# A change to a kernel

A Trainium2 kernel in Tile. Each change is traced through the code before it is run; then its result is given, and at the end why.

## The inputs

From the reference program:

~~~python
kernel_name = 'mk_gnn_resnorm_d2_gnn_r16_8ba629'
~~~

The reference program's inputs, by name, type and shape:

~~~text
x: float32 [6250, 64]
src: int32 [200000]
dst: int32 [200000]
edge_attr_16: float32 [200000, 16]
L0_gnn_W_l1: float32 [128, 64]
L0_gnn_b_l1: float32 [128]
L0_gnn_W_r1: float32 [128, 64]
L0_gnn_W_l2: float32 [64, 128]
L0_gnn_b_l2: float32 [64]
L0_gnn_W_r2: float32 [64, 128]
L1_gnn_W0: float32 [64, 144]
L1_gnn_b0: float32 [64]
L1_gnn_W1: float32 [64, 144]
L1_gnn_b1: float32 [64]
L1_gnn_W2: float32 [64, 144]
L1_gnn_b2: float32 [64]
L1_gnn_g0: float32 [64]
L1_gnn_be0: float32 [64]
L1_gnn_g1: float32 [64]
L1_gnn_be1: float32 [64]
~~~

## The kernel

This version passes the check below. Parts that the changes do not touch are left out, as marked.

~~~python
import math
from contextlib import ExitStack
import numpy as np
import concourse.bass as bass
import concourse.tile as tile
from concourse import mybir
from concourse.masks import make_identity
from concourse._compat import with_exitstack
F32 = mybir.dt.float32
F16 = mybir.dt.float16
BF16 = mybir.dt.bfloat16
F8 = mybir.dt.float8e3
I32 = mybir.dt.int32
# ... lines 14 to 16 left out
PSUM = bass.MemoryType.PSUM
DRAM = bass.MemoryType.DRAM
P = 128
TW = 512
SHIFT = 9
LATER = float(TW)
# ... lines 23 to 25 left out
def general_path(ctx: ExitStack, tc: tile.TileContext, x, src, dst, ea, W_l1, b_l1, W_r1, W_l2, b_l2, W_r2,
               W0, b0, W1, b1, W2, b2, g0, be0, g1, be1, out):
    nc = tc.nc
    N, D = x.shape
    E, EC = ea.shape
    H1 = W_l1.shape[0]
    NB = -(-N // P)
    NPAD = NB * P
    NT = -(-N // TW)
    LASTB = N - (NB - 1) * P
    EXT = EC + 1
    NCH = E // P
    TAIL = E - NCH * P
    GC = 22
    NG = NCH // GC
    assert NG * GC == NCH and GC % 2 == 0 and 0 < TAIL <= P and NB % NGRP == 0
    SPARE = NT * NPAD * TW
    NEL = SPARE + 2 * P
    def tw(j):
        return min(TW, NPAD - j * TW)
    dram = ctx.enter_context(tc.tile_pool(name="dram", bufs=1, space=DRAM))
    adj = dram.tile([NEL, 1], F32, name="adj")
    adj_v = adj[0:SPARE, :].rearrange("(j i p w) o -> j p i (w o)", j=NT, p=P, w=TW)
    const = ctx.enter_context(tc.tile_pool(name="const", bufs=1))
# ... lines 50 to 52 left out
    cnt = const.tile([D, NPAD], F32, name="cnt")
# ... lines 54 to 67 left out
    with tc.tile_pool(name="wload", bufs=2) as wp, tc.tile_pool(name="wps", bufs=2, space=PSUM) as wps:
        def transposed(to, of):
            p = wps.tile([P, P], F32, name="wtr")
            k, m = of.shape
            nc.tensor.transpose(p[:m, :k], of, ident[:k, :k])
            nc.vector.tensor_copy(to, p[:m, :k])
        for to, w in ((wl1T, W_l1), (wr1T, W_r1), (wl2T, W_l2), (wr2T, W_r2)):
            t = wp.tile(list(w.shape), F32, name=f"w_{w.shape[0]}")
            nc.scalar.dma_start(t, w)
            transposed(to, t)
        for n, (w, b) in enumerate(((W0, b0), (W1, b1), (W2, b2))):
# ... lines 79 to 87 left out
        for n, (g, be) in enumerate(((g0, be0), (g1, be1))):
# ... lines 89 to 92 left out
    with tc.tile_pool(name="edge", bufs=1) as ep, tc.tile_pool(name="ework", bufs=3) as ew, \
            tc.tile_pool(name="eps1", bufs=1, space=PSUM) as ps1, \
            tc.tile_pool(name="eps2", bufs=3, space=PSUM) as ps2:
        NC1 = NCH + 1
        ids = {}
        with tc.tile_pool(name="prep", bufs=1) as pp:
            ints = {}
            for nm, a in (("dst", dst), ("src", src)):
                t = pp.tile([P, NC1], I32, name=nm + "_i")
# ... lines 102 to 105 left out
                ids[nm] = ep.tile([P, NC1], F32, name=nm + "_f")
                nc.vector.tensor_copy(ids[nm], t)
            for nm, v, op in (("lo", P - 1, ALU.bitwise_and), ("hi", 7, ALU.logical_shift_right)):
                t = pp.tile([P, NC1], I32, name="part", bufs=2)
                nc.vector.tensor_single_scalar(t, ints["dst"], v, op)
                ids[nm] = ep.tile([P, NC1], F32, name=nm + "_f")
                nc.vector.tensor_copy(ids[nm], t)
            where = ep.tile([P, NC1], I32, name="where")
            t = pp.tile([P, NC1], I32, name="part", bufs=2)
            row = pp.tile([P, NC1], F32, name="row")
            nc.vector.tensor_single_scalar(t, ints["dst"], SHIFT, ALU.logical_shift_right)
            nc.vector.tensor_copy(row, t)
            nc.vector.scalar_tensor_tensor(row, row, float(NPAD), ids["src"], ALU.mult, ALU.add)
            nc.vector.tensor_copy(t, row)
            nc.vector.tensor_single_scalar(where, t, SHIFT, ALU.logical_shift_left)
            t = pp.tile([P, NC1], I32, name="part", bufs=2)
            nc.vector.tensor_single_scalar(t, ints["dst"], TW - 1, ALU.bitwise_and)
            nc.vector.tensor_tensor(where, where, t, ALU.bitwise_or)
        ZW = NPAD
        with tc.tile_pool(name="zero", bufs=1) as zp:
            zero = zp.tile([P, ZW], F32, name="zero")
            nc.gpsimd.memset(zero, 0.0)
            tile_el = NPAD * TW
            for j in range(NT):
                eng = nc.sync if j % 2 == 0 else nc.scalar
                if tw(j) == TW:
                    flat = adj[j * tile_el : (j + 1) * tile_el, :].rearrange("(k p w) o -> k p (w o)", p=P, w=ZW)
                    for k in range(tile_el // (P * ZW)):
                        eng.dma_start(flat[k], zero)
                else:
                    w = tw(j)
                    eng.dma_start(adj_v[j, :, :, 0:w],
                                  zero[:, : NB * w].rearrange("p (i w) -> p i w", w=w))
            nc.sync.dma_start(adj[SPARE:, :].rearrange("(p k) o -> p (k o)", p=P), zero[:, 0:2])
        spare = ep.tile([P, GC], I32, name="spare")
        nc.gpsimd.iota(spare, pattern=[[0, GC // 2], [P, 2]], base=SPARE, channel_multiplier=1)
        order = ep.tile([P, 2, 2 * P], F32, name="order")
        nc.gpsimd.memset(order, 1.0)
        for k in range(2):
            nc.gpsimd.affine_select(out=order[:, k, :], in_=order[:, k, :], compare_op=ALU.is_ge, fill=LATER,
                                    base=-k * P, pattern=[[1, 2 * P]], channel_multiplier=-1)
        iota_lo = ep.tile([P, P], F32, name="iota_lo")
        nc.gpsimd.iota(iota_lo, pattern=[[1, P]], base=0, channel_multiplier=0,
# ... lines 149 to 155 left out
        after = mybir.DependencyInfo(mybir.DependencyClass.Sync, mybir.DependencyReason.DATA)
        def attributes(attr, c, n):
            lo = ew.tile([P, P], F32, name="lo")
            nc.vector.tensor_scalar(lo[:n], iota_lo[:n], ids["lo"][:n, c : c + 1], None, ALU.is_equal)
            rhs = ew.tile([P, NB, EXT], F32, name="rhs")
            hi = ids["hi"][:n, c : c + 1]
            nc.vector.tensor_scalar(rhs[:n, :, EC], iota_lo[:n, :NB], hi, None, ALU.is_equal)
            nc.vector.scalar_tensor_tensor(
                rhs[:n, :, :EC], iota_hi[:n, :NB].unsqueeze(2).to_broadcast([n, NB, EC]), hi,
                attr.unsqueeze(1).to_broadcast([n, NB, EC]), ALU.is_equal, ALU.mult)
            for s, (h0, h1) in enumerate(((0, HA), (HA, NB))):
# ... lines 167 to 169 left out
        def equal_edges(acc, col, c, k, n):
            rows = ps2.tile([P, 2, 2, P], F32, name="rows")
            for s, nm in enumerate(("dst", "src")):
                for i in range(k):
                    nc.tensor.transpose(rows[:n, s, i, :n], ids[nm][:n, c + i : c + i + 1].to_broadcast([n, n]),
                                        ident[:n, :n])
            r = rows[:n].rearrange("p s i e -> p s (i e)")
            for i in range(k):
                eq = ew.tile([P, 2 * P], F32, name="eq")
                eq2 = ew.tile([P, 2 * P], F32, name="eq2")
                w = k * n
                nc.vector.scalar_tensor_tensor(eq[:n, :w], r[:, 0, :w], ids["dst"][:n, c + i : c + i + 1],
                                               order[:n, i, :w], ALU.is_equal, ALU.mult)
                nc.vector.scalar_tensor_tensor(eq2[:n, :w], r[:, 1, :w], ids["src"][:n, c + i : c + i + 1],
                                               eq[:n, :w], ALU.is_equal, ALU.mult,
                                               accum_out=acc[:n, col + i : col + i + 1])
        def scatter(acc, c0, m, n):
            first = ew.tile([P, GC], I32, name="first")
            nc.vector.tensor_single_scalar(first[:n, :m], acc[:n, :m], LATER, ALU.is_lt)
            idx = ew.tile([P, GC], I32, name="idx")
            nc.vector.tensor_copy(idx[:n, :m], spare[:n, :m])
            nc.vector.copy_predicated(idx[:n, :m], first[:n, :m], where[:n, c0 : c0 + m])
            for i in range(m):
                st = nc.gpsimd.indirect_dma_start(
                    out=adj[:, :], out_offset=bass.IndirectOffsetOnAxis(ap=idx[:n, i : i + 1], axis=0),
                    in_=acc[:n, i : i + 1], in_offset=None, compute_op=ALU.add)
# ... lines 196 to 199 left out
                for other in pairs[-2] if len(pairs) > 1 else ():
                    tc.add_manual_dep(st.ins, other.ins.name, after, reason="the same elements of A")
                pairs[-1].append(st)
        for g in range(NG):
            c0 = g * GC
            attr = ew.tile([P, GC, EC], F32, name="attr")
            nc.sync.dma_start(attr, ea_main[:, c0 : c0 + GC, :])
            acc = ew.tile([P, GC], F32, name="acc")
# ... lines 208 to 212 left out
        attr = ew.tile([P, GC, EC], F32, name="attr")
        nc.sync.dma_start(attr[:TAIL, 0, :], ea[NCH * P :, :])
        acc = ew.tile([P, GC], F32, name="acc")
# ... lines 216 to 218 left out
        for s, (h0, h1) in enumerate(((0, HA), (HA, NB))):
# ... lines 220 to 225 left out
    def aggregate(nodes, j):
        w = tw(j)
        m = nodes.shape[2]
        agg = psa.tile([P, TW], F32, name="agg")
        for g in range(NB // NGRP):
            a = ap_.tile([P, NGRP, TW], F32, name="a")
            eng = nc.sync if g % 2 == 0 else nc.scalar
            eng.dma_start(a[:, :, :w], adj_v[j, :, g * NGRP : (g + 1) * NGRP, :w])
# ... lines 234 to 237 left out
    def layer_norm(y, v, nb):
# ... lines 239 to 241 left out
        nc.vector.tensor_reduce(s[:, :nb], v, AX.X, ALU.add)
        nc.vector.tensor_single_scalar(s[:, :nb], s[:, :nb], 1.0 / D, ALU.mult)
        nc.vector.tensor_sub(v, v, s[:, :nb].unsqueeze(2).to_broadcast([P, nb, D]))
        nc.scalar.activation(sq[:, :nb, :], v, AF.Square)
        nc.vector.tensor_reduce(q[:, :nb], sq[:, :nb, :], AX.X, ALU.add)
        nc.scalar.activation(q[:, :nb], q[:, :nb], AF.Sqrt, bias=eps_t, scale=1.0 / D)
        nc.vector.reciprocal(q[:, :nb], q[:, :nb])
        nc.vector.tensor_mul(y, v, q[:, :nb].unsqueeze(2).to_broadcast([P, nb, D]))
    def to_features(to, nodes, b0, nb):
        f = nodes.shape[2]
# ... lines 252 to 254 left out
        nc.scalar.copy(to[:, b0 * P : (b0 + nb) * P], t[:f, :nb, :].rearrange("f i p -> f (i p)"))
    with tc.tile_pool(name="sage", bufs=1) as sp:
        xc = sp.tile([P, NB, 2 * D], F32, name="xc")
        xT = sp.tile([D, NPAD], F32, name="xT")
        h1T = sp.tile([H1, NPAD], F32, name="h1T")
# ... lines 260 to 263 left out
        nc.sync.dma_start(xc[:LASTB, NB - 1, :D], x[(NB - 1) * P :, :])
# ... lines 265 to 274 left out
        for j in range(NT):
            w, s = tw(j), slice(j * TW, j * TW + tw(j))
            nb, bs = w // P, j * TW // P
            agg = aggregate(xc, j)
            nc.scalar.copy(cnt[:, s], agg[D:, :w])
# ... lines 280 to 301 left out
    with tc.tile_pool(name="mp", bufs=1) as mp:
        hT = mp.tile([D, NPAD], F32, name="hT")
        rT = mp.tile([D, NPAD], F32, name="rT")
        ext = mp.tile([EXT, NPAD], F32, name="ext")
# ... lines 306 to 310 left out
        for n in range(3):
            if n < 2:
                stats = work.tile([D, NT, nc.vector.BN_STATS_DIM], F32, name="stats")
            for j in range(NT):
                w, s = tw(j), slice(j * TW, j * TW + tw(j))
# ... lines 316 to 318 left out
                nc.vector.scalar_tensor_tensor(both[:D, :w], cnt[:, s], 1.0, hT[:, s], ALU.add, ALU.mult)
                nc.scalar.copy(both[D:, :w], agg[:D, :w])
# ... lines 321 to 338 left out
                else:
                    assert nb == 1
                    nc.sync.dma_start(out[bs * P :, :], y[:LASTB, 0, :])
# ... lines 342 to 344 left out
            nc.vector.bn_aggr(mv, stats.rearrange("p j s -> p (j s)"))
            sc = work.tile([D, 2], F32, name="sc")
            nc.scalar.activation(sc[:, 0:1], mv[:, 1:2], AF.Sqrt, bias=eps_t[:D])
            nc.vector.reciprocal(sc[:, 0:1], sc[:, 0:1])
            nc.vector.tensor_mul(sc[:, 0:1], sc[:, 0:1], gam[n])
            nc.vector.tensor_mul(sc[:, 1:2], mv[:, 0:1], sc[:, 0:1])
            nc.vector.tensor_sub(sc[:, 1:2], bet[n], sc[:, 1:2])
            for j in range(NT):
                w, s = tw(j), slice(j * TW, j * TW + tw(j))
                nb, bs = w // P, j * TW // P
                nc.scalar.activation(hT[:, s], rT[:, s], AF.Relu, bias=sc[:, 1:2], scale=sc[:, 0:1])
                t = psm.tile([P, 4, P], F32, name="tr")
                for i in range(nb):
# ... lines 358 to 365 stand in the diff
EAG = 32
HOT = 16
RUN = 2048
def expected(N, E, a, b):
    return E * (math.sqrt(min(b, N) / N) - math.sqrt(min(a, N) / N))
def slots_for(m):
    return math.ceil((m + 5 * math.sqrt(m) + 1) / P)
def window_plan(N, E):
    tiles = []
    for a in range(0, N, TW):
        n = min(TW, N - a)
        best, step = [0.0] + [1e18] * n, [None] * (n + 1)
        for i in range(n):
            for w in range(1, min(MAXW, n - i) + 1):
                k = slots_for(expected(N, E, a + i, a + i + w))
# ... lines 381 to 389 left out
def build_order(wins, dense=4):
    halves = []
    for j in range(dense):
        cost, half = 0, sum(k * (6 + w) for _, w, k in wins[j]) / 2
        for q, (_, w, k) in enumerate(wins[j]):
# ... lines 395 to 398 left out
    order = []
    for j in range(dense, len(wins)):
        order.append((j, wins[j], True))
        if halves:
            order.append(halves.pop(0))
    assert not halves
    return order
@with_exitstack
def gnn_kernel(ctx: ExitStack, tc: tile.TileContext, x, src, dst, ea, W_l1, b_l1, W_r1, W_l2, b_l2, W_r2,
               W0, b0, W1, b1, W2, b2, g0, be0, g1, be1, out):
    nc = tc.nc
    pin = tc.keep_in_program_order
    N, D = x.shape
    E, EC = ea.shape
    H1 = W_l1.shape[0]
    NB = -(-N // P)
    NPAD = NB * P
    NT = -(-N // TW)
    LASTB = N - (NB - 1) * P
    EP = max(p for p in range(1, P + 1) if E % (p * NSMP) == 0)
    EC1 = E // EP
    GAP = EC1 // NSMP
    def tw(j):
        return min(TW, NPAD - j * TW)
    wins = window_plan(N, E)
    order = build_order(wins)
    table, first_slot = [], []
    for _, ws, _ in order:
        first_slot.append(len(table))
        for d0, w, k in ws:
            table += [(d0, s * P) for s in range(k)]
    NS = len(table)
    R = -(-NS // P)
    subs = []
    for b in range(NB):
        n, c = slots_for(expected(N, E, b * P, (b + 1) * P)), 0
        while c < n:
            subs.append((b, c, min(EAG, n - c)))
            c += EAG
    assert len(subs) <= P
# ... lines 439 to 455 stand in the diff
        e_np[:, 0, i] = E - g * P
        e_np[:, 1, i] = np.arange(P) * g
        e_np[:, 2, i] = b * P
    c_dram = nc.inline_tensor(c_np, name="slot_table")
# ... lines 460 to 466 stand in the diff
        const = fast.enter_context(tc.tile_pool(name="fconst", bufs=1))
        ident = const.tile([P, P], F32, name="ident")
        make_identity(nc, ident)
        eps_t = const.tile([P, 1], F32, name="eps_t")
        nc.vector.memset(eps_t, EPS)
        res = const.tile([P, NB, D], F32, name="res")
        ext = const.tile([P, NPAD], F32, name="ext")
        cnt = const.tile([P, NB], F32, name="cnt")
        inv = const.tile([P, NB], F32, name="inv")
        parts = [const.tile([P, NB, 3 * D + 2], BF16, name="parts0"), const.tile([P, NB, 3 * D], BF16, name="parts1")]
        cks = const.tile([P, 4], F32, name="cks")
        apool = fast.enter_context(tc.tile_pool(name="fadj", bufs=3))
        work = fast.enter_context(tc.tile_pool(name="fwork", bufs=2))
# ... lines 480 to 489 left out
                maps.append(const.tile([D, 2 * D], F32, name=f"maps{n}"))
            extT.append(const.tile([P, D], F32, name=f"extT{n}"))
            nc.vector.memset(extT[n], 0.0)
        def load_weights():
            def transposed(to, of, at=0):
                p = psm.tile([P, P], F32, name="tr")
                k, m = of.shape
                nc.tensor.transpose(p[:m, :k], of, ident[:k, :k])
                nc.scalar.copy(to, p[:m, :k])
            nc.sync.dma_start(bl1, b_l1.rearrange("(p o) -> p o", o=1))
            nc.sync.dma_start(bl2, b_l2.rearrange("(o d) -> o d", o=1).to_broadcast([P, D]))
            for to, w in ((w1s[:D, :], W_l1), (w1s[D:, :], W_r1), (w2s[:, :D], W_l2), (w2s[:, D:], W_r2)):
# ... lines 502 to 507 stand in the diff
                    nc.sync.dma_start(t[:, 2 * D + r * EC: 2 * D + (r + 1) * EC], w[:, 2 * D:])
                nc.sync.dma_start(t[:, : 2 * D], w[:, : 2 * D])
                nc.sync.dma_start(extT[n][D: D + 1, :], b.rearrange("(o d) -> o d", o=1))
                if n == 0:
                    transposed(catT[0], t[:, : 2 * D])
                else:
                    transposed(maps[n - 1][:, D:], t[:, : D])
                    transposed(maps[n - 1][:, : D], t[:, D: 2 * D])
                transposed(extT[n][: 3 * EC, :], t[:, 2 * D:])
            for n, (g, be) in enumerate(((g0, be0), (g1, be1))):
                gam.append(const.tile([D, 1], F32, name=f"gam{n}"))
                bet.append(const.tile([D, 1], F32, name=f"bet{n}"))
                nc.sync.dma_start(gam[n], g.rearrange("(p o) -> p o", o=1))
                nc.sync.dma_start(bet[n], be.rearrange("(p o) -> p o", o=1))
        def one_hots(to, keys, iota):
            g, n = to.shape[1:]
            nc.vector.tensor_tensor(
                to.rearrange("p g (h two) -> p g h two", two=2),
                iota[:, :n].rearrange("p (h two) -> p h two", two=2).unsqueeze(1).to_broadcast([P, g, n // 2, 2]),
                keys.unsqueeze(2).to_broadcast([P, g, n // 2, 2]), ALU.is_equal)
        def split(to, v, nb):
            r = work.tile([P, 4, D], F32, name="sp_r")
            nc.scalar.copy(to[:, :, 0:D], v)
            nc.vector.tensor_sub(r[:, :nb, :], v, to[:, :, 0:D])
            nc.scalar.copy(to[:, :, D:2 * D], r[:, :nb, :])
            nc.vector.tensor_sub(r[:, :nb, :], r[:, :nb, :], to[:, :, D:2 * D])
            nc.vector.tensor_copy(to[:, :, 2 * D:3 * D], r[:, :nb, :])
        def view(a, j):
            w = tw(j)
            return a[:, : NB * w].rearrange("p (i w) -> p i w", w=w).bitcast(F8)
        def aggregate(psa, pt, tiles, n, src_first=False, feed=None, terms=None, sources=range(NB)):
            views = [view(a, j) for a, j in tiles]
            sums = [psa.tile([P, 4, TW // 2], F32, name="agg") for _ in tiles]
            blocks = [(k, i) for k, (_, j) in enumerate(tiles) for i in range(tw(j) // P)]
# ... lines 542 to 545 left out
            def term(k, i):
                if terms is not None:
                    at = tiles[k][1] * TW + i * P
                    nc.tensor.matmul(sums[k][:, i, : terms[1].shape[1]], terms[0][:, at: at + P], terms[1],
# ... lines 550 to 563 left out
        def add_parts(to, ps, nb):
            nc.vector.tensor_reduce(to, ps[:, :nb, : 3 * D].rearrange("p b (r d) -> p b d r", r=3), AX.X, ALU.add)
        def load_adj(j):
            a = apool.tile([P, NB * TW], mybir.dt.uint8, name="a")
            eng = nc.sync if j % 2 == 0 else nc.scalar
            eng.dma_start(a[:, : NB * tw(j)], adj8[j])
            return a
        def layer_norm(y, v, nb):
# ... lines 572 to 574 left out
            nc.vector.tensor_reduce(s[:, :nb], v, AX.X, ALU.add)
            nc.vector.tensor_single_scalar(s[:, :nb], s[:, :nb], 1.0 / D, ALU.mult)
            nc.vector.tensor_sub(v, v, s[:, :nb].unsqueeze(2).to_broadcast([P, nb, D]))
            nc.scalar.activation(sq[:, :nb, :], v, AF.Square)
            nc.vector.tensor_reduce(q[:, :nb], sq[:, :nb, :], AX.X, ALU.add)
            nc.scalar.activation(q[:, :nb], q[:, :nb], AF.Sqrt, bias=eps_t, scale=1.0 / D)
            nc.vector.reciprocal(q[:, :nb], q[:, :nb])
            nc.vector.tensor_mul(y, v, q[:, :nb].unsqueeze(2).to_broadcast([P, nb, D]))
        def transposed_tile(nd, nb):
# ... lines 584 to 587 left out
            nc.scalar.copy(mx[:, : nb * P], t[:, :nb, :].rearrange("f i p -> f (i p)"))
            return mx
        def first_layer(psa1, a, j):
            w, s = tw(j), slice(j * TW, j * TW + tw(j))
# ... lines 592 to 598 left out
            nc.scalar.copy(nd[:, :nb, D:], res[:, bs: bs + nb, :])
            add_parts(nd[:, :nb, :D], ps, nb)
            nc.vector.tensor_mul(nd[:, :nb, :D], nd[:, :nb, :D], ic.unsqueeze(2).to_broadcast([P, nb, D]))
# ... lines 602 to 610 left out
            nc.scalar.copy(z[:, :nb, :], pz[:, :nb, :D])
            nc.vector.tensor_add(res[:, bs: bs + nb, :], pz[:, :nb, D:], res[:, bs: bs + nb, :])
            split(parts[1][:, bs: bs + nb, :], z[:, :nb, :], nb)
        with ExitStack() as bld:
            ep = bld.enter_context(tc.tile_pool(name="edge", bufs=1))
            tab = ep.tile([P, 3, R + 1], F32, name="tab")
            etab = ep.tile([P, 3, NSUB], F32, name="etab")
            start_i = ep.tile([P, R + 1], I32, name="start_i")
            esub_i = ep.tile([P, NSUB], I32, name="esub_i")
            esub_f = ep.tile([P, 2, NSUB], F32, name="esub_f")
            rel = ep.tile([P, NSUB, EAG], F16, name="rel")
            iota = ep.tile([P, 512], F16, name="iota")
            nc.gpsimd.iota(iota, pattern=[[1, 512]], base=0, channel_multiplier=0,
                           allow_small_or_imprecise_dtypes=True)
            slots = bld.enter_context(ExitStack())
            pp = slots.enter_context(tc.tile_pool(name="prep", bufs=1))
            ew = slots.enter_context(tc.tile_pool(name="ework", bufs=2))
# ... lines 628 to 673 stand in the diff
            def near_samples(g):
                t0, t1 = SEARCH[g][0], min(SEARCH[g][1], R + 1)
# ... lines 676 to 682 stand in the diff
                        nc.tensor.matmul(c1[:, t: t + 1], less[g % 2][:, q, (t - t0) * P: (t - t0 + 1) * P], one[:EP, :],
# ... lines 684 to 698 stand in the diff
                pin(nc.vector.tensor_copy(start_i[:, s], near[:, s]))
            def first_attributes():
                stp = psm.tile([P, P], F32, name="lin")
                nc.tensor.transpose(stp, near[:, R: R + 1].to_broadcast([P, P]), ident)
                es = esub_f[:, 0, :]
                nc.vector.tensor_tensor(es, stp[:, :NSUB], etab[:, 0, :], ALU.min)
# ... lines 705 to 765 stand in the diff
                    made[c // HOT] = lo
                return made[c // HOT][:, c % HOT, :]
            built = {}
            def build(u):
                j, ws, last_step = order[u]
                if j not in built:
                    built[j] = apool.tile([P, NB * TW], mybir.dt.uint8, name="a")
                    if (j + 1) * TW > N:
                        nc.gpsimd.memset(built[j].bitcast(I32), 0)
                a = built[j]
                av = view(a, j)
                done = first_slot[u]
                todo, banks, at = [], [], 0
                for d0, w, k in ws:
                    if not banks or banks[-1][1] + w > MAXW:
                        banks.append([d0 - j * TW, 0])
                        at = 0
                    banks[-1][1] += w
                    todo += [(done + s, w * NB, len(banks) - 1, at, s == 0, s == k - 1) for s in range(k)]
                    done += k
                    at += w * NB
                runs = []
                for e, (slot, wc, *_) in enumerate(todo):
                    wp = wc + wc % 2
                    if not (runs and e and todo[e - 1][1] == wc and slot % P and (len(runs[-1]) + 1) * wp <= RUN):
                        runs.append([])
                    runs[-1].append(e)
                of_run = {e: (r[0], len(r), i) for r in runs for i, e in enumerate(r)}
                pair = rhs = None
                for e, (slot, wc, bank, col, first, last) in enumerate(todo):
# ... lines 796 to 804 stand in the diff
                    ends = e + 1 == len(todo) or todo[e + 1][2] != bank
                    if not ends or (bank % 2 == 0 and e + 1 < len(todo)):
                        continue
                    of = banks[bank // 2 * 2: bank + 1]
                    if len(of) == 2 and of[0][1] == of[1][1]:
                        (o, nd), _ = of
                        nc.scalar.activation(
                            av[:, :, o: o + 2 * nd].rearrange("p h (two d) -> p h two d", two=2),
                            pair[:, :, : nd * NB].rearrange("p two (d h) -> p h two d", h=NB), AF.Copy, saturate=False)
                    else:
                        for two, (o, nd) in enumerate(of):
                            nc.scalar.activation(av[:, :, o: o + nd],
                                                 pair[:, two, : nd * NB].rearrange("p (d h) -> p h d", h=NB),
                                                 AF.Copy, saturate=False)
                if not last_step:
# ... lines 820 to 826 stand in the diff
                    nc.gpsimd.memset(ids, 0)
                for i in range(max((t - first) * n, 0), min(max((t - first + 1) * n, 0), NSUB)):
                    g = subs[i][2]
                    nc.sync.dma_start(ids[:, i, :g], dst[bass.ds(start_of(i), P * g)].rearrange("(p c) -> p c", p=P))
            def start_of(i):
                return nc.values_load(esub_i[0:1, i: i + 1], engines=[mybir.EngineType.SP], min_val=0, max_val=E - subs[i][2] * P,
                                      skip_runtime_bounds_check_because="the position is a sum of counts and was clamped")
            def relative_dst():
                def each(v):
                    return v.unsqueeze(2).to_broadcast([P, NSUB, EAG])
                f = ids.bitcast(F32)
                nc.vector.tensor_tensor(pen, iota[:, :EAG].unsqueeze(1).to_broadcast([P, NSUB, EAG]),
                                        each(esub_f[:, 1, :]), ALU.is_lt)
                pin(nc.vector.tensor_tensor(f, ids, each(etab[:, 2, :]), ALU.subtract))
                nc.vector.scalar_tensor_tensor(rel, pen, -8192.0, f, ALU.mult, ALU.add)
            def attributes(todo):
                for i in todo:
# ... lines 844 to 847 left out
                    e32 = ew.tile([P, EAG, EC], F32, name="e32", bufs=3)
                    nc.sync.dma_start(e32[:, :g, :], ea[bass.ds(start_of(i), P * g), :].rearrange("(p c) f -> p c f", p=P))
                    d2 = ew.tile([P, EAG, 2], F16, name="e_d2")
                    nc.scalar.copy(d2[:, :g, :], rel[:, i, :g].unsqueeze(2).to_broadcast([P, g, 2]))
                    lhs, r = lhss[i % 2], e32[:, :g, :]
                    nc.scalar.copy(lhs[:, :g, 0:EC], r)
                    nc.vector.tensor_sub(r, r, lhs[:, :g, 0:EC])
                    nc.scalar.copy(lhs[:, :g, EC:2 * EC], r)
                    nc.vector.tensor_sub(r, r, lhs[:, :g, EC:2 * EC])
                    nc.scalar.copy(lhs[:, :g, 2 * EC:3 * EC], r)
                    for q in range(g):
                        if q % HOT == 0:
                            oh = hot.tile([P, HOT, P], BF16, name="lo")
                            n = min(HOT, g - q)
                            one_hots(oh[:, :n, :], d2[:, q: q + n, :], iota)
                        nc.tensor.matmul(ps[:, :P], lhs[:, q, :], oh[:, q % HOT, :], start=(c == 0 and q == 0),
# ... lines 864 to 867 left out
            for u, (j, _, _) in enumerate(order):
# ... lines 869 to 871 left out
                if u == len(order) - 1:
# ... lines 873 to 883 left out
            ew = bld.enter_context(tc.tile_pool(name="awork", bufs=2))
            hot = bld.enter_context(tc.tile_pool(name="ahot", bufs=2))
            lhss = [ew.tile([P, EAG, P], BF16, name=f"lhs{k}", bufs=1) for k in range(2)]
# ... lines 887 to 889 left out
            selfl = ew.tile([P, 1], F32, name="selfl", bufs=1)
# ... lines 891 to 893 left out
            per = -(-NSUB // NT)
            pair = aggregate(psa, parts[1], [(load_adj(j), j) for j in range(2)], 3 * D, True, lambda b: None,
                             sources=[b for j in ready for b in range(j * TW // P, (j * TW + tw(j)) // P)])
            for j in range(NT):
# ... lines 898 to 900 left out
                attributes(range(j * per, min((j + 1) * per, NSUB)))
                v = work.tile([P, 4, D], F32, name="z")
                add_parts(v[:, :nb, :], ps, nb)
                nc.vector.tensor_mul(v[:, :nb, :], v[:, :nb, :],
                                     inv[:, bs: bs + nb].unsqueeze(2).to_broadcast([P, nb, D]))
                nc.vector.tensor_add(v[:, :nb, :], v[:, :nb, :], res[:, bs: bs + nb, :])
                nc.vector.tensor_tensor(v[:, :nb, :], v[:, :nb, :], bl2.unsqueeze(1).to_broadcast([P, nb, D]), ALU.add)
                layer_norm(res[:, bs: bs + nb, :], v[:, :nb, :], nb)
                split(parts[0][:, bs: bs + nb, :], res[:, bs: bs + nb, :], nb)
            nc.vector.memset(cks, 0.0)
            nc.vector.tensor_reduce(cks[:, 0:1], cnt, AX.X, ALU.add)
            nc.vector.tensor_reduce(cks[D: D + 1, 1:2], ext[D: D + 1, :], AX.X, ALU.add)
# ... lines 913 to 917 left out
            nc.vector.tensor_single_scalar(bad[:, 0:1], tot[:, 0:1], float(E), ALU.is_equal)
            nc.vector.tensor_single_scalar(bad[:, 1:2], tot[:, 1:2], float(E + NPAD), ALU.is_equal)
            nc.vector.tensor_tensor(bad[:, 2:3], bad[:, 0:1], bad[:, 1:2], ALU.mult)
            ok_d = dram.tile([1, 1], I32, name="ok_d")
            ok_i = const.tile([P, 1], I32, name="ok_i")
# ... lines 923 to 925 left out
        hr = mp.tile([D, NPAD], F32, name="hr")
        own = mp.tile([P, NB, D], F32, name="own")
        ok_s = mp.tile([1, 1], I32, name="ok_s")
        psu = fast.enter_context(tc.tile_pool(name="fpsu", bufs=2, space=PSUM))
        nc.sync.dma_start(ok_s, ok_d)
        nc.vector.tensor_single_scalar(inv, cnt, 1.0, ALU.add)
        def next_input(n, b, sc, pt):
            nb, s = min(4, NB - b), slice(b * P, min(b + 4, NB) * P)
# ... lines 934 to 940 left out
            nc.vector.tensor_mul(o, u[:, :nb, D:], inv[:, b: b + nb].unsqueeze(2).to_broadcast([P, nb, D]))
# ... lines 942 to 945 left out
        def first_message(j, ps, stats):
            w, s = tw(j), slice(j * TW, j * TW + tw(j))
            nb, bs = w // P, j * TW // P
            h = res[:, bs: bs + nb, :]
            nd = work.tile([P, 4, P], F32, name="nd")
            nc.gpsimd.tensor_tensor(nd[:, :nb, :D], h, inv[:, bs: bs + nb].unsqueeze(2).to_broadcast([P, nb, D]), ALU.mult)
# ... lines 952 to 959 left out
        def message_layer(n, j, ps, stats):
            w, s = tw(j), slice(j * TW, j * TW + tw(j))
# ... lines 962 to 972 left out
            nc.vector.scalar_tensor_tensor(v[:, :nb, :], v[:, :nb, :], 0.0, res[:, bs: bs + nb, :], ALU.max, ALU.add)
# ... lines 974 to 977 left out
            else:
                assert nb == 1
                nc.sync.dma_start(out[bs * P:, :], y[:LASTB, 0, :])
        sc = None
        for n in range(3):
# ... lines 983 to 998 left out
            for j, ps in enumerate(sums):
# ... lines 1000 to 1014 left out
    with tc.If(ok_r == 0):
        general_path(tc, x, src, dst, ea, W_l1, b_l1, W_r1, W_l2, b_l2, W_r2,
                     W0, b0, W1, b1, W2, b2, g0, be0, g1, be1, out)
_INS = ['x', 'src', 'dst', 'edge_attr_16', 'L0_gnn_W_l1', 'L0_gnn_b_l1', 'L0_gnn_W_r1', 'L0_gnn_W_l2', 'L0_gnn_b_l2',
        'L0_gnn_W_r2', 'L1_gnn_W0', 'L1_gnn_b0', 'L1_gnn_W1', 'L1_gnn_b1', 'L1_gnn_W2', 'L1_gnn_b2', 'L1_gnn_g0',
        'L1_gnn_be0', 'L1_gnn_g1', 'L1_gnn_be1']
_OUTS = [((6250, 64), 'float32')]
def kernel(**inputs):
# ... lines 1023 to 1029 left out
    for name in _INS:
        a = _np.ascontiguousarray(inputs[name])
        arrays[f"in_{name}_dram"] = a
        args.append(nc.dram_tensor(f"in_{name}_dram", a.shape, _mybir.dt.from_np(a.dtype), kind="ExternalInput").ap())
    for i, (shape, dtype) in enumerate(_OUTS):
        dt = _mybir.dt.from_np(_np.dtype(dtype))
        args.append(nc.dram_tensor(f"out_{i}_dram", shape, dt, kind="ExternalOutput").ap())
# ... lines 1037 to 1041 left out
~~~

## The check

Each version is built for the chip and then run in the instruction-level simulator with its race detector on. The run must end, and the outputs must be finite and agree with the reference within bounds. A version can fail by a data race, a semaphore race, a deadlock, NaN or inf, wrong values, a read of memory that it has not written, or a refusal by the build. The simulator fills memory that was never written with NaN and refuses most reads of bytes that still belong to an earlier tile. Tile gives a tile its slot at its first write; tiles of one tag take their slots in the order in which the code first writes them, while other ready work may be reordered; a deadlock over slots is found when the kernel is built.

## Change 1, to the kernel above

~~~diff
--- before.py
+++ after.py
@@ -358,8 +358,7 @@
                     nc.tensor.transpose(t[:, i, :D], hT[:, (bs + i) * P : (bs + i + 1) * P], ident[:D, :D])
                 nc.vector.tensor_copy(h[:, bs : bs + nb, :], t[:, :nb, :D])
             nodes = h
-TAG = 1 << 29
-SBITS = 13
+NONE = 8191
 NSMP = 4
 SEARCH = ((0, 1, -1, -1), (1, 5, -1, 0), (5, 11, 1, 2), (11, 16, 3, 4), (16, 99, 5, 6))
 MAXW = 10
@@ -439,17 +438,15 @@
     last_b = {b: i for i, (b, _, _) in enumerate(subs)}
     PADE = P * (max(max(k for _, _, k in ws) for ws in wins) + 1)
     PADE = max(PADE, P * EAG)
-    NCMB = -(-(E + PADE) // P) * P
-    def bits(d):
-        return np.array(d << SBITS | TAG, np.int32).view(np.float32)
+    PADE = -(-PADE // 64) * 64
     c_np = np.zeros((P, 3, R + 1), np.float32)
-    c_np[:, 0] = bits(8190)
+    c_np[:, 0] = 8190
     c_np[:, 2] = 8190 * NB
     for s, (d0, off) in enumerate(table):
-        c_np[s % P, :, s // P] = bits(d0), off, d0 * NB
+        c_np[s % P, :, s // P] = d0, off, d0 * NB
     for i, (b, c, _) in enumerate(subs):
-        c_np[i, :2, R] = bits(b * P), c * P
-    t_np = np.ascontiguousarray(c_np[:, 0].T).reshape(1, -1)
+        c_np[i, :2, R] = b * P, c * P
+    t_np = np.ascontiguousarray(c_np[:, 0].T).reshape(1, -1).astype(np.int16)
     NSUB = len(subs)
     e_np = np.zeros((P, 3, NSUB), np.float32)
     for i, (b, c, g) in enumerate(subs):
@@ -460,7 +457,7 @@
     e_dram = nc.inline_tensor(e_np, name="attr_table")
     t_dram = nc.inline_tensor(t_np, name="first_edges")
     dram = ctx.enter_context(tc.tile_pool(name="fdram", bufs=1, space=DRAM))
-    cmb_d = dram.tile([NCMB, 1], I32, name="cmb_d")
+    ends = [dram.tile([E + PADE, 1], I32, name=f"ends{i}") for i in range(2)]
     adj8 = [dram.tile([P, NB * tw(j)], mybir.dt.uint8, name=f"adj8_{j}") for j in range(NT)]
     ok_t = None
     with ExitStack() as fast:
@@ -502,6 +499,7 @@
                 t = spare(w.shape[1])[: w.shape[0], :]
                 nc.sync.dma_start(t, w)
                 transposed(to, t)
+            load_x()
             for n, (w, b) in enumerate(((W0, b0), (W1, b1), (W2, b2))):
                 t = spare(2 * D + 3 * EC)[:D, :]
                 for r in range(3):
@@ -628,46 +626,42 @@
             hot = slots.enter_context(tc.tile_pool(name="hot", bufs=3))
             psd = slots.enter_context(tc.tile_pool(name="psd", bufs=2, space=PSUM))
             psa1 = slots.enter_context(tc.tile_pool(name="fpsa1", bufs=1, space=PSUM))
-            scratch = apool.tile([P, NB * TW], mybir.dt.uint8, name="a")
             room = ext.bitcast(mybir.dt.uint8)
-            cmb = scratch[:EP, : 4 * EC1].bitcast(I32)
-            sr = scratch[:EP, 4 * EC1: 8 * EC1].bitcast(I32)
-            thr = scratch[:EP, 8 * EC1: 8 * EC1 + 4 * P * (R + 1)].bitcast(F32)
             most = max(min(b, R + 1) - a for a, b, *_ in SEARCH)
             size = 2 * NSMP * P * most
             less = [room[:EP, i * size: (i + 1) * size].bitcast(BF16).rearrange("p (q s) -> p q s", q=NSMP) for i in range(2)]
-            assert R < 23
+            assert R < 23 and max(2 * size, size + 4 * NSUB * EAG) <= 4 * NPAD - 2 * P * (R + 1) and 2 * NSUB * EAG <= size
             free = [parts[1].rearrange("p b c -> p (b c)").bitcast(F32)]
             def spare(n):
                 k = free[0].shape[1] - n
                 t, free[0] = free[0][:, k:], free[0][:, :k]
                 return t
-            pad = spare((NCMB - E) // 64).bitcast(I32)
-            nc.sync.dma_start(cmb, dst.rearrange("(p c) -> p c", p=EP))
-            nc.scalar.dma_start(sr, src.rearrange("(p c) -> p c", p=EP))
-            nc.gpsimd.memset(pad, 8191 << SBITS | TAG)
+            smp = pp.tile([EP, NSMP], I32, name="smp")
+            thr = room[:EP, 4 * NPAD - 2 * P * (R + 1):].bitcast(mybir.dt.int16)
+            early = SEARCH[1][1] * P
+            t_ap = t_dram.ap() if hasattr(t_dram, "ap") else t_dram
+            pad = spare(2 * PADE // 64).bitcast(I32).rearrange("p (i c) -> p i c", i=2)
+            nc.sync.dma_start(smp, dst.rearrange("(p q c) -> p q c", p=EP, q=NSMP)[:, :, 0])
+            nc.scalar.dma_start(thr[:, :early], t_ap[:, :early].to_broadcast([EP, early]))
+            for end, of, eng in ((ends[0], dst, nc.sync), (ends[1], src, nc.scalar)):
+                eng.dma_start(end[0: E, :].rearrange("(p c) o -> p (c o)", p=80), of.rearrange("(p c) -> p c", p=80))
+            nc.scalar.dma_start(tab, c_dram.ap() if hasattr(c_dram, "ap") else c_dram)
+            nc.gpsimd.memset(pad[:, 0, :], NONE)
+            nc.gpsimd.memset(pad[:, 1, :], 0)
             one = pp.tile([P, 1], BF16, name="one")
             nc.gpsimd.memset(one, 1.0)
-            early = SEARCH[1][1] * P
-            t_ap = t_dram.ap() if hasattr(t_dram, "ap") else t_dram
-            nc.scalar.dma_start(thr[:, :early], t_ap[:, :early].to_broadcast([EP, early]))
-            nc.scalar.dma_start(tab, c_dram.ap() if hasattr(c_dram, "ap") else c_dram)
-            nc.scalar.dma_start(cmb_d[E: NCMB, :].rearrange("(p c) o -> p (c o)", p=64), pad[:64, :])
-            nc.vector.memset(res[:, NB - 1, :], 0.0)
-            nc.sync.dma_start(res[:, : NB - 1, :], x[0: (NB - 1) * P, :].rearrange("(b p) d -> p b d", p=P))
-            nc.sync.dma_start(res[:LASTB, NB - 1, :], x[(NB - 1) * P:, :])
+            for end, i in zip(ends, range(2)):
+                nc.sync.dma_start(end[E:, :].rearrange("(p c) o -> p (c o)", p=64), pad[:64, i, :])
             nc.gpsimd.memset(parts[0][:, :, 3 * D: 3 * D + 1], 1.0)
-            smp = pp.tile([EP, NSMP], I32, name="smp")
-            every = slice(0, (NSMP - 1) * GAP + 1, GAP)
-            def combine(to, d_, s_):
-                nc.vector.tensor_scalar(to, d_, TAG >> SBITS, SBITS, ALU.bitwise_or, ALU.logical_shift_left)
-                pin(nc.vector.tensor_tensor(to, to, s_, ALU.bitwise_or))
-            combine(smp, cmb[:, every], sr[:, every])
-            combine(cmb, cmb, sr)
-            nc.scalar.dma_start(cmb_d[0: E, :].rearrange("(p c) o -> p (c o)", p=EP), cmb)
+            smf = pp.tile([EP, NSMP], F32, name="smf")
+            nc.vector.tensor_copy(smf, smp)
+            def load_x():
+                pin(nc.vector.memset(res[:, :, 0:1], 0.0))
+                nc.sync.dma_start(res[:, : NB - 1, :], x[0: (NB - 1) * P, :].rearrange("(b p) d -> p b d", p=P))
+                nc.sync.dma_start(res[:LASTB, NB - 1, :], x[(NB - 1) * P:, :])
             blks = [spare(GAP).bitcast(I32) for _ in range(most)]
             junk = spare(GAP // 2).bitcast(BF16)
-            assert free[0].shape[1] >= (order[0][0] * TW + TW) // P * 3 * D // 2
+            assert free[0].shape[1] >= (order[0][0] * TW + TW) // P * 3 * D // 2 and first_slot[4] > SEARCH[-1][3] * P
             near = pp.tile([P, R + 1], F32, name="near")
             pos = pp.tile([P, R + 1], I32, name="pos")
             c2 = pp.tile([P, R + 1], F32, name="c2")
@@ -676,7 +670,7 @@
                 s, n = slice(t0, t1), (t1 - t0) * P
                 for q in range(NSMP):
                     pin(nc.vector.tensor_scalar(less[g % 2][:, q, :n], thr[:, t0 * P: t1 * P],
-                                                smp[:, q: q + 1].bitcast(F32), None, ALU.is_gt))
+                                                smf[:, q: q + 1], None, ALU.is_gt))
                 c1 = psm.tile([P, R + 1], F32, name="lin")
                 for t in range(t0, t1):
                     for q in range(NSMP):
@@ -684,15 +678,16 @@
                                          start=(q == 0), stop=(q == NSMP - 1))
                 pin(nc.vector.tensor_scalar(near[:, s], c1[:, s], -1.0, 0.0, ALU.add, ALU.max))
                 pin(nc.vector.tensor_single_scalar(pos[:, s], near[:, s], float(GAP), ALU.mult))
-                for t in range(t0, t1):
+            def gather_behind(g):
+                for t in range(SEARCH[g][0], min(SEARCH[g][1], R + 1)):
                     pin(nc.gpsimd.indirect_dma_start(
-                        out=blks[t % most], out_offset=None, in_=cmb_d[:, :],
+                        out=blks[t % most], out_offset=None, in_=dst.rearrange("(e o) -> e o", o=1),
                         in_offset=bass.IndirectOffsetOnAxis(ap=pos[:, t: t + 1], axis=0)))
             def first_edges(g):
                 t0, t1 = SEARCH[g][0], min(SEARCH[g][1], R + 1)
                 s = slice(t0, t1)
                 for t in range(t0, t1):
-                    pin(nc.vector.tensor_scalar(junk, blks[t % most].bitcast(F32), tab[:, 0, t: t + 1], None,
+                    pin(nc.vector.tensor_scalar(junk, blks[t % most], tab[:, 0, t: t + 1], None,
                                                 ALU.is_lt, ALU.add, accum_out=c2[:, t: t + 1]))
                 nc.vector.scalar_tensor_tensor(near[:, s], near[:, s], float(GAP), c2[:, s], ALU.mult, ALU.add)
                 nc.vector.tensor_add(near[:, s], near[:, s], tab[:, 1, s])
@@ -705,61 +700,64 @@
                 nc.vector.tensor_add(es, es, etab[:, 1, :])
                 nc.vector.tensor_copy(esub_i, es)
                 nc.vector.tensor_sub(esub_f[:, 1, :], stp[:, :NSUB], es)
-            def search(t):
-                if t < 0:
-                    near_samples(0)
-                    near_samples(1)
-                    split_x(0, 2)
-                    first_edges(0)
-                    split_x(2, 5)
-                    return
-                for g, (_, _, t0, t1) in enumerate(SEARCH):
-                    if t == t1:
-                        first_edges(g)
-                        if g == len(SEARCH) - 1:
-                            first_attributes()
-                for g, (_, _, t0, t1) in enumerate(SEARCH):
-                    if t == t0:
-                        near_samples(g)
             def split_x(c0, c1):
                 for b in range(c0 * 4, min(c1 * 4, NB), 4):
                     nb = min(4, NB - b)
                     split(parts[0][:, b: b + nb, :], res[:, b: b + nb, :], nb)
-            search(-1)
-            load_weights()
-            nc.scalar.dma_start(etab, e_dram.ap() if hasattr(e_dram, "ap") else e_dram)
-            nc.sync.dma_start(thr[:, early:], t_ap[:, early:].to_broadcast([EP, P * (R + 1) - early]))
-            cols = {}
+            cols, fetched = {}, {}
+            def fetch(t):
+                fetched[t] = rows = ew.tile([P, 2, P], I32, name="rows")
+                for end, i in zip(ends, range(2)):
+                    pin(nc.gpsimd.indirect_dma_start(
+                        out=rows[:, i, :], out_offset=None, in_=end[:, :],
+                        in_offset=bass.IndirectOffsetOnAxis(ap=start_i[:, t: t + 1], axis=0)))
             def columns(t):
-                if t in cols:
-                    return cols[t]
-                rows = ew.tile([P, P], I32, name="rows")
-                pin(nc.gpsimd.indirect_dma_start(
-                    out=rows, out_offset=None, in_=cmb_d[:, :],
-                    in_offset=bass.IndirectOffsetOnAxis(ap=start_i[:, t: t + 1], axis=0)))
-                search(t)
-                if t == 0:
-                    split_x(5, NB)
+                rows = fetched.pop(t)
                 hi = ew.tile([P, P], I32, name="hi")
                 key = ew.tile([P, 2, P], F32, name="key")
-                nc.vector.tensor_scalar(hi, rows, 7, 63, ALU.logical_shift_right, ALU.bitwise_and)
-                dl = ew.tile([P, P], I32, name="dl")
-                nc.vector.tensor_scalar(dl, rows, SBITS, (1 << SBITS) - 1, ALU.logical_shift_right, ALU.bitwise_and)
-                nc.vector.tensor_single_scalar(rows, rows, P - 1, ALU.bitwise_and)
-                nc.scalar.copy(key[:, 1, :], rows)
-                nc.vector.scalar_tensor_tensor(key[:, 0, :], dl, float(NB), hi, ALU.mult, ALU.add)
+                nc.vector.tensor_single_scalar(hi, rows[:, 1, :], 7, ALU.logical_shift_right)
+                nc.vector.scalar_tensor_tensor(key[:, 0, :], rows[:, 0, :], float(NB), hi, ALU.mult, ALU.add)
+                nc.vector.scalar_tensor_tensor(key[:, 1, :], hi, -float(P), rows[:, 1, :], ALU.mult, ALU.add)
                 nc.vector.tensor_scalar(key[:, 0, :], key[:, 0, :], tab[:, 2, t: t + 1], 2000.0, ALU.subtract, ALU.min)
                 kp = psm.tile([P, 2, P], F32, name="lin")
                 for i in range(2):
                     nc.tensor.transpose(kp[:, i, :], key[:, i, :], ident)
-                gather_dst(t)
                 k2 = ew.tile([P, 2, P, 2], F16, name="k2")
                 nc.scalar.copy(k2, kp.unsqueeze(3).to_broadcast([P, 2, P, 2]))
                 cols[t] = k2, {}
                 cols.pop(t - 2, None)
-                return cols[t]
+            def on_slot(slot):
+                t, c = divmod(slot, P)
+                if c == (32 if t == 0 else 0):
+                    for g, (*_, t1) in enumerate(SEARCH):
+                        if t == t1:
+                            first_edges(g)
+                            if g == len(SEARCH) - 1:
+                                first_attributes()
+                    if t + 1 < R:
+                        fetch(t + 1)
+                    for g, (_, _, t0, _) in enumerate(SEARCH):
+                        if t == t0:
+                            near_samples(g)
+                            gather_behind(g)
+                    gather_dst(t)
+                if c == (96 if t == 0 else 64) and t + 1 < R:
+                    columns(t + 1)
+                if t == 0 and 48 <= c and c % HOT == 0:
+                    n = -(-NB // 4)
+                    split_x((c - 48) // HOT * n // 5, (c - 32) // HOT * n // 5)
+            near_samples(0)
+            gather_behind(0)
+            near_samples(1)
+            first_edges(0)
+            fetch(0)
+            gather_behind(1)
+            columns(0)
+            load_weights()
+            nc.sync.dma_start(thr[:, early:], t_ap[:, early:].to_broadcast([EP, P * (R + 1) - early]))
+            nc.sync.dma_start(etab, e_dram.ap() if hasattr(e_dram, "ap") else e_dram)
             def lo_hot(t, c):
-                k2, made = columns(t)
+                k2, made = cols[t]
                 if c // HOT not in made:
                     lo = hot.tile([P, HOT, P], BF16, name="lo")
                     one_hots(lo, k2[:, 1, c // HOT * HOT: (c // HOT + 1) * HOT, :], iota)
@@ -796,9 +794,10 @@
                     t, c = divmod(slot, P)
                     wp = wc + wc % 2
                     e0, g, i = of_run[e]
+                    on_slot(slot)
                     if i == 0:
                         rhs = hot.tile([P, RUN], BF16, name="rhs")[:, : g * wp].rearrange("p (g n) -> p g n", n=wp)
-                        one_hots(rhs, columns(t)[0][:, 0, c: c + g, :], iota)
+                        one_hots(rhs, cols[t][0][:, 0, c: c + g, :], iota)
                     if bank % 2 == 0 and first and col == 0:
                         pair = psd.tile([P, 2, 512], F32, name="pair")
                     nc.tensor.matmul(pair[:, bank % 2, col: col + wc], lo_hot(t, c), rhs[:, i, :wc], start=first, stop=last)
@@ -820,7 +819,7 @@
                     return None
                 nc.sync.dma_start(adj8[j], a[:, : NB * tw(j)])
                 return a
-            ids = room[:, 2 * size: 2 * size + 4 * NSUB * EAG].bitcast(I32).rearrange("p (i g) -> p i g", g=EAG)
+            ids = room[:, size: size + 4 * NSUB * EAG].bitcast(I32).rearrange("p (i g) -> p i g", g=EAG)
             pen = room[:, : 2 * NSUB * EAG].bitcast(F16).rearrange("p (i g) -> p i g", g=EAG)
             def gather_dst(t, first=SEARCH[-1][3] + 1, n=36):
                 if t == first:
~~~

### Trace

1. The diff in order, a line each.
 - `TAG` and `SBITS` go, and `NONE = 8191` arrives.
 - `PADE` is rounded to 64. The tables hold plain `d0`, and `t_np` is int16.
 - `cmb_d` becomes two DRAM tiles `ends[0]`, `ends[1]` of `E + PADE` rows.
 - `load_weights` calls `load_x()`.
 - The `scratch` tile of tag "a" goes. `thr` moves to the tail of `room` (bytes of `ext`), `smp` is loaded directly, and `smf` is new.
 - The loads of `x` into `res` move into `load_x`, and the memset before them changes shape.
 - `gather_behind` splits off `near_samples`, reading `dst` itself.
 - `search` and the lazy `columns` become `fetch`, `columns` and `on_slot`.
 - `build` calls `on_slot(slot)`. `ids` starts at byte `size`.

2. Sizes. N = 6250 and D = 64 give NB = 49, NPAD = 6272, NT = 13, LASTB = 6250 - 48*128 = 106. The assert `NG * GC == NCH` with GC = 22 fits E = 200000 (NCH = 1562 = 22*71, TAIL 64). Then EP = 125, EC1 = 1600, GAP = 400, and 80 divides E.

3. Do the regions of `room` overlap? `ext` has 25088 bytes per partition. With `most` = 6, `size` = 6144, so the two `less` buffers end at 12288. NSUB works out near 72, so `ids` spans 6144 to about 15360 and `pen` takes 4608. For R near 20, `thr` starts at 25088 - 256*21 = 19712. The new assert covers exactly these bounds. `ids` overlaps `less[1]`, whose last reader is group 3 at t = 3; `ids` is first written at t = 7. It closes.

4. Does `spare` still fit? `parts[1]` gives 49*192/2 = 4704 words. The largest single window is near 22 slots, so PADE = 4096 by `P * EAG`. `pad` takes 128, `blks` 2400, `junk` 200, leaving 1976. The assert wants 20*192/2 = 1920. The second clause wants `first_slot[4]` above 768; two sparse tiles of about 150 slots and two halves of about 350 give about 1000. These are estimates, but both hold.

5. Are the search values equal to the old ones? The old key put `dst` above `src`, and the threshold had zero low bits, so "key < threshold" meant `dst < d0`. Now `less` is `thr > smf`, and `blks < tab` counts inside the block. `pos` is at most 499*400 = 199600, and 400 words end at 200000 = E, inside `dst`. A filler threshold of 8190 gives 499*400 + 400 = E, and the fetch reads E to E+127, inside the pad. Int16 holds 8190.

6. Keys. `key[:,0]` is dst*49 + (src >> 7), at most 8191*49 + 48, below 2^24, so exact by the Trainium skill's VectorE page, which computes in fp32. It is then clamped to 2000, exact in F16. `key[:,1]` is src - 128*hi. Pad edges have dst 8191, which clamps to 2000, beyond any window of at most 490 columns. No value changes.

7. Does `on_slot` produce things before they are read?
 - Before the loop: near 0, gather 0, near 1, `first_edges(0)`, `fetch(0)`, gather 1, `columns(0)`.
 - Slot 32: `first_edges(1)` writes `start_i` 1 to 4, then `fetch(1)`. Slot 96: `columns(1)`. Slot 128 reads `cols[1]`.
 - t = 4, c = 0: `fetch(5)` needs group 2, finished at t = 2. t = 15: `fetch(16)` needs group 4, finished at t = 6.
 - `rows` and `k2` rotate over two buffers; `columns(t+1)` comes after every read of t-1. `fetched.pop(t)` always finds its entry.
 The name `ends` inside `build` is a local flag, and `fetch` keeps the outer list. It closes.

8. Gathers read `ends`; who writes them? Rows 0 to E come from the two DRAM copies, and rows E on from `pad[:64, i, :]` with 64*64 = 4096 words. Both halves of `pad` are memset. These are tile accesses, so Tile orders them. The strided `smp` load of 500 single words is slow, one descriptor per element by the Trainium skill's DMA page; that page states no refusal.

9. Now `res`. The removed lines were `nc.vector.memset(res[:, NB - 1, :], 0.0)` followed by the two loads of `x`. The new ones are `pin(nc.vector.memset(res[:, :, 0:1], 0.0))` and the same two loads. Which bytes of block 48 are written? The memset writes column 0 on all 128 partitions. The first load covers blocks 0 to 47. The second covers `res[:LASTB, NB - 1, :]`, partitions 0 to 105. Partitions 106 to 127, columns 1 to 63 of block 48 have no writer: 22*63 words.

10. Are they read? At t = 0, c = 112, n = 13 and `split_x(10, 13)` runs b = 40, 44, 48. For b = 48, nb = 1 and `split(parts[0][:, 48:49, :], res[:, 48:49, :], 1)` starts with `nc.scalar.copy(to[:, :, 0:D], v)` over all 128 partitions. No printed line writes those words earlier; `first_layer` updates `res` later, from `res` itself. `res` is a tile of the single-buffer `fconst` pool, opened at the start of the fast path, so no earlier printed SBUF tile could have left finite data there. An unprinted memset would make the removed one redundant, and none shows.

11. Does a zero weight hide it? `parts[0]` block 48 is a source block (`sources=range(NB)`) of the aggregation matmul, contracting over 128 partitions. The adjacency of a padding source is 0, and 0 times NaN is NaN in the sum, so every destination would take it. `first_layer` also copies `res` into `nd` for block 48. The simulator fills the unwritten words with NaN, so the split copies NaN into `parts[0]` on any schedule.

12. Weighing. Search, keys, fetch timing and space close. What remains is certain and independent of order: the zeroing of the padding rows shrank to one column while a full read stayed. The forecast is NaN turning up on the way, at the split of the last block or the first aggregation after it. The same fault could also be named as a read of unwritten memory, the second possibility.

Verdict before the run: it produces NaN or inf (chance of passing: 6 in 100).

### Result

The version read memory that it had not written, or went out of bounds.

~~~text
RuntimeError: Attempt to read data for sbuf tensor res_82 (id: 8) accessed memory that's partially uninitialized
~~~

## Trying a fix

Steps 9 and 10 found it. The message's tensor `res_82` is `res`, whose block 48 has no writer on partitions 106 to 127, columns 1 to 63, while `split` reads it whole. The repair must zero that block before `x` is loaded, keeping the new pinned memset.

~~~diff
--- before.py
+++ after.py
@@ -658,4 +658,5 @@
             def load_x():
                 pin(nc.vector.memset(res[:, :, 0:1], 0.0))
+                pin(nc.vector.memset(res[:, NB - 1, :], 0.0))
                 nc.sync.dma_start(res[:, : NB - 1, :], x[0: (NB - 1) * P, :].rearrange("(b p) d -> p b d", p=P))
                 nc.sync.dma_start(res[:LASTB, NB - 1, :], x[(NB - 1) * P:, :])
~~~

The second memset writes all 64 columns of block 48 on all 128 partitions, and the load of rows 0 to 105 follows it by the tracked overlap. The pinned column memset stays, and so does the point at which `x` is loaded. No space is added. What remains is a fault that the early stop hid, perhaps in the new fetch order or the `room` regions, but steps 3 to 8 found those consistent. Chance of passing: 88 in 100.

The patched version passed the check.

The run confirms that zeroing block 48 before the loads of `x` cures the fault, with the column memset and `load_x` kept; the patched version was not run on a chip. The cause's "must zero that block" is too wide: columns 1 to 63 would do, as the kept memset writes column 0. The tracked overlap with the load already orders the added memset, so the run does not show that its `pin` is needed. No overlap of buffers is given up.

## Why change 1 failed

The deciding rule is that every word of memory a copy such as the one in `split` reads must have been written; it comes from the check, whose simulator here refused the read itself. Before the change, `nc.vector.memset(res[:, NB - 1, :], 0.0)` protected the rows past `LASTB`, since it covered the whole last block ahead of the partial load.

Chip, not run: the words would hold leftover bits. Zero adjacency entries would cancel finite leftovers but not NaN or inf, so harm is unclear.

The trace in hindsight. The cause was right, the manner of failure was not. Steps 9 and 10 decided it, and their count of unwritten words and the reach of `split_x(10, 13)` hold.

Step 11 is false in "so the split copies NaN into `parts[0]` on any schedule": the simulator refused the read of `res` itself, so no NaN got that far. Step 12 repeats this in its forecast of "NaN turning up on the way", which was not met. It placed the true outcome second.

Step 2 took E = 200000, step 3 took R and NSUB as estimates, and step 4 did the same with the slot counts. The failing run does not settle the values of the search or the fetch; the patched version's pass supports what steps 3 to 8 concluded, without proving each estimate.

To carry over. When a change narrows or moves a memset that sits before a partial load, count the partitions and columns the loads leave unwritten and look for a later read over the full tile. Here the check refuses that read at once, before any NaN can spread.
